# A change to a kernel

A Trainium2 kernel in raw Bass. Each change is traced through the code before it is run; then its result is given, and at the end why.

## The inputs

The reference program's inputs, by name, type and shape:

~~~text
x: float32 [16, 256, 256]
ctx_1024: float32 [16, 256, 256]
g_xattn: float32 [1]
g_ffn: float32 [1]
L0_xattn_W_kv: float32 [512, 256]
L0_xattn_b_kv: float32 [512]
L0_xattn_W_out: float32 [256, 256]
L0_xattn_b_out: float32 [256]
L0_ffn_gate_w: float32 [8, 256]
L0_ffn_w1: float32 [8, 256, 1024]
L0_ffn_w2: float32 [8, 1024, 256]
~~~

## The kernel

This version passes the check below. Parts that the changes do not touch are left out, as marked.

~~~python
from contextlib import ExitStack
import concourse.bass as bass
from concourse import mybir
def flamingo_gated_block_kernel(nc, x, ctx_in, g_xattn, g_ffn, W_kv, b_kv, W_out, b_out, gate_w, w1, w2, out):
    fp32 = mybir.dt.float32
    bf16 = mybir.dt.bfloat16
    f32r = mybir.dt.float32r
    u32 = mybir.dt.uint32
    ALU = mybir.AluOpType
    ACT = mybir.ActivationFunctionType
    AX = mybir.AxisListType
    B, T, D = x.shape
    E, _, F = w1.shape
    P = 128
    H = 16
    DK = D // H
    CAP = 2 * T // E
    G = 4
    BG = B // G
    J = T // P
    TG = BG * J
    DC = D // P
    FC = F // P
    PR = BG // 2
    START, EARLY, LATE, FIRST_ROUTING, ROUTING = (11, 11), (12, 11), (12, 13), (9, 8), (4, 12)
    HR = 8
    HV, HP = max(LATE), H - min(ROUTING)
    EPS = 1e-5
    Q = 4
    FQ = F // Q
    NT = G * TG
    NE = G * E
    LAG = 3
    XB = 6
    N0 = E + LAG
    R0 = BG * E
    R2 = J * R0
    n1 = NT - N0 + 1
    gl = G - 1
    routing = lambda s: s % TG == 2 and s > TG
    summed = lambda t: 0 < t < N0
    heads = lambda t: (START if t == 0 else FIRST_ROUTING if t == N0 - 1 else EARLY if t < N0 - 1 else
                       ROUTING if routing(t) else LATE)
    Sc_count = lambda t: t + 1 + min(t, N0 - 1)
    quarters = lambda s: [divmod(i, Q) for i in range(3 * s + (s > 0), min(3 * s + 4, Q * E) + (s == N0 - 2))] if s < N0 - 1 else []
    assert 2 * CAP == P and TG == E and BG == 4 and n1 == NE - E - 2
    x_t = x.rearrange("b (j p) c -> (b j) p c", p=P)
    c_t = ctx_in.rearrange("b (j p) c -> (b j) p c", p=P)
    o_t = out.rearrange("b (j p) c -> (b j) p c", p=P)
    out_rows = out.rearrange("b t c -> (b t) c")
    w1_q = w1.rearrange("e (c p) (q f) -> e q p c f", p=P, q=Q)
    w2_d = w2.rearrange("e (f p) d -> e p f d", p=P)
    w1x_d = nc.dram_tensor("w1_parts", [E * Q, P, 2, DC, FQ], fp32).ap()
    xn_d = [nc.dram_tensor(f"xn_scratch{g}", [TG * P, D], fp32).ap() for g in range(G)]
    es = ExitStack()
    with es:
        def sb(name, shape, dt=fp32):
            return es.enter_context(nc.sbuf_tensor(name, shape, dt))
        def sb_overlaid(first, second):
            with nc.sbuf_tensor(*first) as one:
                pass
            return one, sb(*second)
        def sem(name):
            return es.enter_context(nc.semaphore(name))
        def sems(name, k):
            return [sem(f"{name}{i}") for i in range(k)]
        ident = sb("ident", [P, P])
        minus_ident = sb("minus_ident", [P, P], f32r)
        ones_b = sb("ones_b", [3, P], bf16)
        neg_half = sb("neg_half", [P, 2])
        tanh_g = sb("tanh_g", [P, 2])
        gates = sb("gates", [P, 2])
        row_base = sb("row_base", [P, 2, PR])
        wkvT = sb("wkvT", [P, DC, 2 * D])
        woT = sb("woT", [P, DC, D])
        gwT = sb("gwT", [P, DC, E])
        bias_b = sb("bias_b", [3, 3 * D], bf16)
        xt = sb("xt", [P, XB, D])
        ct = sb("ct", [P, 2, D])
        ctT = sb("ctT", [P, DC, P])
        q = sb("q", [P, 2, D])
        kvs = sb("kvs", [P, 2, 2 * D])
        hp1, prod_v = sb_overlaid(("hp1", [P, HV * DK * DK], f32r), ("prod_v", [P, HV * DK * DK], fp32))
        prod_p = sb("prod_p", [P, HP * DK * DK])
        wrow = prod_v[:, 0:6 * D].rearrange("p (a c) -> p a c", c=D)
        bias_row = prod_v[0:1, 6 * D:9 * D]
        gwrow = prod_v[0:E, 9 * D:10 * D]
        bias_pc = prod_p[0:1, :].bitcast(bf16)[:, 0:9 * D].rearrange("o (k n) -> o k n", k=3)
        tree_a = sb("tree_a", [P, HP * DK * 8])
        tree_b = sb("tree_b", [P, HP * DK * 4])
        tree_c = sb("tree_c", [P, HP * DK * 2])
        S = sb("S", [P, H * DK])
        Sc = sb("Sc", [P, H * DK])
        Ex = sb("Ex", [P, H * DK])
        den = sb("den", [P, H])
        co = sb("co", [P, D])
        con = sb("con", [P, D])
        coT = sb("coT", [P, DC, P])
        x2 = sb("x2", [P, 2, D])
        x_junk = sb("x_junk", [P, D])
        x_sum = sb("x_sum", [P, 1])
        sum_max = sb("sum_max", [P, HR])
        x_mean = sb("x_mean", [P, 4])
        x_square = sb("x_square", [P, 1])
        x_shift = sb("x_shift", [P, 1])
        eps = sb("eps", [P, 1])
        exp_warm = sb("exp_warm", [P, 1])
        x2_sum = sb("x2_sum", [P, 1])
        x2_square = sb("x2_square", [P, 1])
        x2_mean = sb("x2_mean", [P, 2])
        x2_shift = sb("x2_shift", [P, 1])
        ve = sb("ve", [P, 2])
        rs = sb("rs", [P, 2, 2])
        xn = sb("xn", [P, 2, D])
        xnT = sb("xnT", [P, DC, P])
        lg = sb("lg", [P, J, BG, E])
        lgs = sb("lgs", [P, J, BG, E])
        pe_ = sb("pe_", [P, J, BG, E])
        gsum = sb("gsum", [P, J * BG])
        pr = sb("pr", [P, J, BG, E])
        work = sb("work", [R2, P])
        top_p = sb("top_p", [R2, CAP])
        top_i = sb("top_i", [R2, CAP], u32)
        top_f = sb("top_f", [R2, CAP])
        late_p = sb("late_p", [R0, CAP])
        late_f = sb("late_f", [R0, CAP])
        earlier = sb("earlier", [R0, CAP])
        id_gap = sb("id_gap", [R0, CAP])
        lists2 = sb("lists2", [R0, 2, 2, CAP])
        spare = sb("spare", [P, 1])
        ids = sb("ids", [P, 2, PR * E], u32)
        gts = sb("gts", [P, 2, PR * E])
        xg = sb("xg", [P, 2, PR, D])
        xin = sb("xin", [P, 2, 2, DC, BG * CAP], f32r)
        hl, hT = sb_overlaid(("hl", [P, 2, FC, BG * CAP], f32r), ("hT", [P, 2, FC, BG * CAP], fp32))
        w1in, w1s = sb_overlaid(("w1in", [P, Q, 2, DC, FQ], fp32), ("w1s", [P, Q, 2, DC, FQ], f32r))
        w2l, w2s = sb_overlaid(("w2l", [P, 2, FC, D], f32r), ("w2s", [P, 2, FC, D], fp32))
        w1raw = sb("w1raw", [P, 2, Q, DC, FQ])
        w2h = sb("w2h", [P, FC, D], f32r)
        hp0, prod_s = sb_overlaid(("hp0", [P, FC, BG * CAP], f32r), ("prod_s", [P, DK * HR * DK], fp32))
        hh = [hp0[:, :, :], hp1[:, 0:FC * BG * CAP].rearrange("p (f n) -> p f n", f=FC)]
        ys = sb("ys", [P, 2, PR, D])
        bank = [es.enter_context(nc.psum_tensor(f"bank{i}", [P, 512], fp32)) for i in range(8)]
        KV, S0, S1, HB, YB, XT = bank[0:2], bank[2], bank[3], bank[4:6], bank[6], bank[7]
        LB = HB + [XT]
        SP = YB[:, 0:HR * DK]
        rest_loaded = sem("rest_loaded")
        setup_loaded, setup_b, gates_loaded, gates_tanh = sem("setup_loaded"), sem("setup_b"), sem("gates_loaded"), sem("gates_tanh")
        ident_ready, consts_ready, base_ready = sem("ident_ready"), sem("consts_ready"), sem("base_ready")
        setup_t, setup_ev = sem("setup_t"), sem("setup_ev")
        bias_rows, bias_step, bias_moved = sem("bias_rows"), sem("bias_step"), sem("bias_moved")
        grec_ready, eps_ready, ve_set, shift_ready = sem("grec_ready"), sem("eps_ready"), sem("ve_set"), sem("shift_ready")
        shift2_ready = sem("shift2_ready")
        x_loaded, c_loaded = sems("x_loaded", XB), sems("c_loaded", 2)
        ctT_psum, ctT_ready, kv_psum, kvs_ready = sem("ctT_psum"), sem("ctT_ready"), sem("kv_psum"), sem("kvs_ready")
# ... lines 156 to 160 left out
        Sv_done, Sp_done, mx_done, Sc_ready, E_ready, den_done, rden_done = (
            sem("Sv_done"), sem("Sp_done"), sem("mx_done"), sem("Sc_ready"), sem("E_ready"), sem("den_done"), sem("rden_done"))
        cov_done, cop_done, con_ready = sem("cov_done"), sem("cop_done"), sem("con_ready")
# ... lines 164 to 183 left out
        def _(sp):
            def load_x(t):
                if t >= XB:
                    sp.wait_ge(x2_ready, t - XB + 1)
                sp.dma_start(xt[:, t % XB, :], x_t[t]).then_inc(x_loaded[t % XB], 16)
            def load_c(t):
                if t >= 2:
                    sp.wait_ge(ctT_psum, t - 1)
                sp.dma_start(ct[:, t % 2, :], c_t[t]).then_inc(c_loaded[t % 2], 16)
            def store_x2(t):
                sp.wait_ge(x2_ready, t + 1)
                sp.dma_start(o_t[t], x2[:, t % 2, :]).then_inc(x2_stored[t % 2], 16)
            def store_xn(t):
                sp.wait_ge(xn_ready, t + 1)
                sp.dma_start(xn_d[t // TG][P * (t % TG):P * (t % TG) + P, :], xn[:, t % 2, :]).then_inc(xn_stored[t % 2], 16)
            def load_w1(n, k):
                if n > 0:
                    sp.wait_ge(h_psum, Q * (n - 1) + k + 1)
                sp.dma_start(w1in[:, k], w1x_d[Q * (n % E) + k]).then_inc(w1_loaded[k], 16)
            def load_raw(e, k):
                if e > 1:
                    sp.wait_ge(low_psum, Q * (e - 2) + k + 1)
                sp.dma_start(w1raw[:, e % 2, k], w1_q[e, k]).then_inc(raw_loaded[e % 2][k], 16)
            def store_parts(e, k):
                sp.wait_ge(low_made, Q * e + k + 1)
                sp.dma_start(w1x_d[Q * e + k], w1s[:, k].bitcast(fp32)).then_inc(parts_stored[k], 16)
            def load_w2(n):
                if n >= 2:
                    sp.wait_ge(y_psum, 2 * (n - 1))
                sp.dma_start(w2s[:, n % 2, :, :], w2_d[n % E]).then_inc(w2_loaded[n % 2], 16)
# ... lines 214 to 236 left out
            for s in range(NT):
                n = s - N0
                if s + 3 < NT:
                    load_c(s + 3)
                if s == N0 - 1:
                    for k in range(Q):
                        sp.wait_ge(parts_stored[k], 16 * E)
# ... lines 244 to 247 left out
                if s + 4 < NT:
                    load_x(s + 4)
                for e, k in quarters(s)[0:1]:
                    store_parts(e, k)
                    if e + 2 < E:
                        load_raw(e + 2, k)
                if 2 <= s <= NT + 1:
                    store_xn(s - 2)
                for e, k in quarters(s)[1:]:
                    store_parts(e, k)
                    if e + 2 < E:
# ... lines 259 to 283 left out
        def _(pool):
# ... lines 285 to 300 left out
            def rsqrt(n):
                if n < NT:
                    pool.wait_ge(vex_ready, n + 1)
                if n >= 4:
                    pool.wait_ge(ve_ready, n - 3)
                if n >= 2:
                    pool.wait_ge(q_ready, min(n - 1, NT))
                if n >= 6:
                    pool.wait_ge(xn_ready, n - 5)
                pool.tensor_tensor(rs[:, n % 2, :], ve[:, :], neg_half[:, :], ALU.pow).then_inc(rs_ready, 1)
            def scores(t):
                hk = heads(t)[0]
                qi = q[:, t % 2, :].rearrange("p (h d) -> p h d", d=DK)[:, hk:H, :]
                Kv = kvs[:, t % 2, 0:D].rearrange("p (t d) -> p t d", d=DK)
                pool.wait_ge(q_ready, t + 1)
                pool.wait_ge(kvs_ready, t + 1)
                if t > 0:
                    pool.wait_ge(Sc_ready, Sc_count(t - 1))
                share(H - hk, Kv, qi, S[:, hk * DK:H * DK], 2 * t, Sp_done, 1 if t == 0 else t + 2 if routing(t) else None)
            def values(t):
                hc = heads(t)[1]
                Vv = kvs[:, t % 2, D:2 * D].rearrange("p (d t) -> p d t", t=DK)
                Ev = Ex[:, :].rearrange("p (h t) -> p h t", t=DK)[:, hc:H, :]
                pool.wait_ge(E_ready, t + 1)
                if t > 0:
                    pool.wait_ge(con_ready, t)
                share(H - hc, Vv, Ev, co[:, hc * DK:H * DK], 2 * t + 1, cop_done)
            def gather(n):
                g, e = n // E, n % E
                if e == 0:
                    pool.wait_ge(ids_ready, 2 * (g + 1))
                    for stored in xn_stored:
                        pool.wait_ge(stored, 16 * (TG // 2) * (g + 1))
                if n >= 2:
                    pool.wait_ge(xt_psum, n - 1)
                for p in range(PR):
                    pool.indirect_dma_start(out=xg[:, n % 2, p, :], out_offset=None, in_=xn_d[g][:, :],
                                            in_offset=bass.IndirectOffsetOnAxis(ap=ids[:, g % 2, p * E + e:p * E + e + 1], axis=0)
                                            ).then_inc(xg_loaded[n % 2][p], 16)
            def add_rows(n):
                g, e = n // E, n % E
                if e == 0:
                    for stored in x2_stored:
                        pool.wait_ge(stored, 16 * (TG // 2) * (g + 1))
                for p in range(PR):
                    pool.wait_ge(y_ready, 2 * n + p + 1)
                    if n > 0:
                        pool.wait_ge(added[p], 16 * n)
                    pool.indirect_dma_start(out=out_rows[:, :],
                                            out_offset=bass.IndirectOffsetOnAxis(ap=ids[:, g % 2, p * E + e:p * E + e + 1], axis=0),
                                            in_=ys[:, n % 2, p, :], in_offset=None, element_offset=g * TG * P * D,
                                            compute_op=ALU.add).then_inc(added[p], 16)
            def rows_in(s):
                m = s - E - 1
                if m >= 0 and m % E != 0 and m < NE:
                    gather(m)
            def first_rows_in(s):
                m = s - E - 2
                if m >= 0 and m % E == 0 and m < NE:
                    gather(m)
            def rows_out(s):
                if 0 <= s - N0 - 2 < NE:
                    add_rows(s - N0 - 2)
            pool.memset(neg_half[:, :], -0.5).then_inc(consts_ready, 1)
            pool.memset(ident[:, :], 0.0).then_inc(ident_ready, 1)
# ... lines 366 to 380 left out
            for s in range(NT):
                scores(s)
                if not routing(s):
                    rsqrt(s + 2)
                rows_out(s)
                first_rows_in(s)
                if not routing(s):
                    rows_in(s)
                values(s)
                if routing(s):
                    rows_in(s)
            rsqrt(NT + 2)
# ... lines 393 to 406 left out
        def _(dve):
            def wait_apart(sem, value):
                dve.wait_ge(sem, value)
                dve.memset(spare[:, :], 0.0)
            def products(heads, in0, in1, dst, n, done):
                full = [P, heads, DK, DK]
                in0, in1 = in0.unsqueeze(1).broadcast_to(full), in1.unsqueeze(2).broadcast_to(full)
                pv = prod_v[:, 0:heads * DK * DK].rearrange("p (h a b) -> p h a b", a=DK, b=DK)
                dve.tensor_tensor(pv, in0, in1, ALU.mult).then_inc(prodv_s, 1)
                dve.wait_ge(prodv_s, n + 1)
                dve.tensor_reduce(dst, prod_v[:, 0:heads * DK * DK].rearrange("p (r b) -> p r b", b=DK), axis=AX.X, op=ALU.add).then_inc(done, 1)
            def summed_products(t, half):
# ... lines 419 to 423 left out
                if half == 0:
                    dve.wait_ge(kv_psum, t + 1)
                    dve.wait_ge(q_ready, t + 1)
                    if t > 1:
                        dve.wait_ge(sums_psum, t - 1)
                else:
                    dve.wait_ge(kvs_ready, t + 1)
                dve.tensor_tensor(pv, Kp, qi, ALU.mult).then_inc(prods_ready, 1)
            def residual(t):
                dve.wait_ge(wo_psum, t + 1)
                if t >= 2:
                    dve.wait_ge(x2_stored[t % 2], 16 * (t // 2))
                dve.scalar_tensor_tensor(x2[:, t % 2, :], S0[:, 0:D], tanh_g[:, 0:1], xt[:, t % XB, :],
                                         ALU.mult, ALU.add).then_inc(x2_ready, 1)
            def tile(t):
# ... lines 439 to 442 left out
                Vp = kvp[:, D:2 * D].rearrange("p (d t) -> p d t", t=DK)
                h0 = HR if summed(t) else 0
                qi = q[:, t % 2, :].rearrange("p (h d) -> p h d", d=DK)[:, h0:hk, :]
                Ev = Ex[:, :].rearrange("p (h t) -> p h t", t=DK)
                dve.wait_ge(kvs_ready, t + 1)
                dve.wait_ge(q_ready, t + 1)
                products(hk - h0, Kp, qi, S[:, h0 * DK:hk * DK], 2 * t, Sv_done)
                if summed(t + 1):
                    summed_products(t + 1, 0)
                if routing(t):
                    choose_tokens(t // TG - 1)
                if t > 0:
                    dve.wait_ge(E_ready, t)
                Sv = S[:, :].rearrange("p (h t) -> p h t", t=DK)
                Sd = Sc[:, :].rearrange("p (h t) -> p h t", t=DK)
                if summed(t):
                    dve.wait_ge(sums_psum, t)
                    Sm = SP.rearrange("p (h t) -> p h t", t=DK)
                    dve.reduce_max(sum_max[:, :], Sm, AX.X).then_inc(mx_done, 1)
                    dve.wait_ge(mx_done, Sc_count(t) - 1)
                    dve.tensor_tensor(Sd[:, 0:HR], Sm, sum_max[:, :].unsqueeze(2).broadcast_to([P, HR, DK]),
                                      ALU.subtract).then_inc(Sc_ready, 1)
                dve.wait_ge(Sp_done, t + 1)
                dve.wait_ge(Sv_done, t + 1)
                dve.reduce_max(row_max[:, h0:H], Sv[:, h0:H], AX.X).then_inc(mx_done, 1)
                dve.wait_ge(mx_done, Sc_count(t))
                dve.tensor_tensor(Sd[:, h0:H], Sv[:, h0:H], row_max[:, h0:H].unsqueeze(2).broadcast_to([P, H - h0, DK]),
                                  ALU.subtract).then_inc(Sc_ready, 1)
                if summed(t + 1):
                    summed_products(t + 1, 1)
                if t > 0:
                    residual(t - 1)
                if routing(t):
                    routes(t // TG - 1)
                dve.wait_ge(E_ready, t + 1)
                dve.tensor_reduce(den[:, :], Ev, axis=AX.X, op=ALU.add).then_inc(den_done, 1)
                products(hc, Vp, Ev[:, 0:hc, :], co[:, 0:hc * DK], 2 * t + 1, cov_done)
                if 0 <= t - N0 + 1:
                    low_tokens(t - N0 + 1)
                if routing(t + 1):
                    gate_start(t // TG - 1)
                dve.wait_ge(den_done, t + 1)
                dve.reciprocal(row_rec, den[:, :]).then_inc(rden_done, 1)
# ... lines 486 to 490 left out
                dve.tensor_tensor(con[:, :].rearrange("p (h d) -> p h d", d=DK), co[:, :].rearrange("p (h d) -> p h d", d=DK),
                                  row_rec.unsqueeze(2).broadcast_to([P, H, DK]), ALU.mult).then_inc(con_ready, 1)
            v8 = lambda m: m[:, :, :, :].rearrange("p j b e -> p (j b) e")
            gmx, grec = KV[1][:, 2 * H:2 * H + J * BG], KV[1][:, 3 * H:3 * H + J * BG]
            bc = lambda m: m.unsqueeze(2).broadcast_to([P, J * BG, E])
            def gate_start(g):
                dve.wait_ge(lg_ready, TG * (g + 1))
                dve.reduce_max(gmx, v8(lg), AX.X).then_inc(gstep, 1)
                dve.wait_ge(gstep, 3 * g + 1)
                dve.tensor_tensor(v8(lgs), v8(lg), bc(gmx), ALU.subtract).then_inc(gstep, 1)
            def gate_probs(g):
                dve.wait_ge(gexp_ready, g + 1)
                dve.reduce_sum(gsum[:, :], v8(pe_), AX.X).then_inc(gstep, 1)
                dve.wait_ge(gstep, 3 * g + 3)
                dve.reciprocal(grec, gsum[:, :]).then_inc(grec_ready, 1)
                dve.wait_ge(grec_ready, g + 1)
                dve.tensor_tensor(v8(pr), v8(pe_), bc(grec), ALU.mult).then_inc(pr_ready, 1)
            def take_probs(g):
                dve.wait_ge(prT_psum, g + 1)
                dve.tensor_copy(work[:, :], XT[0:R2, 0:P]).then_inc(work_ready, 1)
                wait_apart(work_ready, g + 1)
                if g > 0:
                    dve.wait_ge(route_psum, g)
            def top_rounds(g, rounds):
                for r in rounds:
                    n = g * (CAP // 8) + r
                    eight = slice(8 * r, 8 * r + 8)
                    dve.max(top_p[:, eight], work[:, :]).then_inc(found8, 1)
                    wait_apart(found8, n + 1)
                    if r < CAP // 8 - 1:
                        dve.max_index(top_i[:, eight], top_p[:, eight], work[:, :])
                        dve.match_replace(work[:, :], top_p[:, eight], work[:, :], -1.0).then_inc(round_done, 1)
                    else:
                        dve.max_index(top_i[:, eight], top_p[:, eight], work[:, :]).then_inc(round_done, 1)
                    wait_apart(round_done, n + 1)
            def lists_out(g):
                twice = lambda m: m.unsqueeze(1).broadcast_to([R0, 2, CAP])
                backward = lambda m: m[:, ::-1]
                dve.tensor_copy(top_f[:, :], top_i[:, :]).then_inc(index_cast, 1)
                dve.tensor_copy(late_p[:, :], top_p[R0:R2, :]).then_inc(late_moved, 1)
# ... lines 531 to 542 left out
            def choose_tokens(g):
                take_probs(g)
                top_rounds(g, range(CAP // 8))
                lists_out(g)
# ... lines 547 to 560 left out
            def low_tokens(n):
                dve.wait_ge(xh_ready, n + 1)
                dve.tensor_tensor(xin[:, n % 2, 1].rearrange("p c n -> p (c n)"), XT[:, :],
                                  xin[:, n % 2, 0].rearrange("p c n -> p (c n)").bitcast(fp32), ALU.subtract).then_inc(xin_ready, 1)
# ... lines 565 to 603 left out
            for t in range(NT):
                tile(t)
                if routing(t + 1):
                    gate_probs(t // TG - 1)
            residual(NT - 1)
            low_tokens(n1)
# ... lines 610 to 620 left out
        def _(act):
            def copy(dst, src, done):
                act.activation(dst, src, ACT.Copy).then_inc(done, 1)
            def take_ctT(t):
                act.wait_ge(ctT_psum, t + 1)
                copy(ctT[:, :, :].rearrange("p c t -> p (c t)"), S0[:, 0:D], ctT_ready)
            def take_kv(t):
                act.wait_ge(kv_psum, t + 1)
                if summed(t):
                    act.wait_ge(prods_ready, 2 * t - 1)
                if t >= 2:
                    act.wait_ge(cop_done, t - 1)
                copy(kvs[:, t % 2, :], KV[t % 2][:, :], kvs_ready)
            def exponentials(t):
                act.wait_ge(Sc_ready, Sc_count(t))
                if t > 0:
                    act.wait_ge(cov_done, t)
                    act.wait_ge(cop_done, t)
                act.activation(Ex[:, :], Sc[:, :], ACT.Exp, scale=DK ** -0.5).then_inc(E_ready, 1)
            def take_coT(t):
                act.wait_ge(coT_psum, t + 1)
                copy(coT[:, :, :].rearrange("p c t -> p (c t)"), S1[:, 0:D], coT_ready)
            def x_stats(t):
                act.wait_ge(x_loaded[t % XB], 16 * (t // XB) + 16)
                act.activation(x_junk[:, :], xt[:, t % XB, :], ACT.Copy, accum_out=x_sum[:, :]).then_inc(x_step, 1)
                act.wait_ge(x_step, 3 * t + 1)
                act.activation(x_mean[:, t % 4:t % 4 + 1], x_sum[:, :], ACT.Copy, scale=-1.0 / D).then_inc(x_step, 1)
                act.wait_ge(x_step, 3 * t + 2)
                act.activation(x_junk[:, :], xt[:, t % XB, :], ACT.Square, bias=x_mean[:, t % 4:t % 4 + 1],
                               accum_out=x_square[:, :]).then_inc(x_step, 1)
                act.wait_ge(x_step, 3 * t + 3)
                if t > 0:
                    act.wait_ge(rs_ready, t)
                act.activation(ve[:, 0:1], x_square[:, :], ACT.Identity, bias=eps[:, :], scale=1.0 / D).then_inc(vex_ready, 1)
            def x2_stats(t):
                act.wait_ge(x2_ready, t + 1)
                act.activation(x_junk[:, :], x2[:, t % 2, :], ACT.Copy, accum_out=x2_sum[:, :]).then_inc(x2_step, 1)
                act.wait_ge(x2_step, 3 * t + 1)
                act.activation(x2_mean[:, t % 2:t % 2 + 1], x2_sum[:, :], ACT.Copy, scale=-1.0 / D).then_inc(x2_step, 1)
                act.wait_ge(x2_step, 3 * t + 2)
                act.activation(x_junk[:, :], x2[:, t % 2, :], ACT.Square, bias=x2_mean[:, t % 2:t % 2 + 1],
                               accum_out=x2_square[:, :]).then_inc(x2_step, 1)
                act.wait_ge(x2_step, 3 * t + 3)
                act.wait_ge(rs_ready, t + 4)
                act.activation(ve[:, 1:2], x2_square[:, :], ACT.Identity, bias=eps[:, :], scale=1.0 / D).then_inc(ve_ready, 1)
            def make_q(t):
                act.wait_ge(rs_ready, t + 1)
                act.activation(x_shift[:, :], x_mean[:, t % 4:t % 4 + 1], ACT.Copy, scale=rs[:, t % 2, 0:1]).then_inc(shift_ready, 1)
                act.wait_ge(shift_ready, t + 1)
                if t >= 2:
                    act.wait_ge(Sv_done, t - 1)
                    act.wait_ge(Sp_done, t - 1)
                act.activation(q[:, t % 2, :], xt[:, t % XB, :], ACT.Identity, bias=x_shift[:, :], scale=rs[:, t % 2, 0:1]).then_inc(q_ready, 1)
            def make_xn(t):
                act.wait_ge(rs_ready, t + 5)
                act.activation(x2_shift[:, :], x2_mean[:, t % 2:t % 2 + 1], ACT.Copy, scale=rs[:, t % 2, 1:2]).then_inc(shift2_ready, 1)
                act.wait_ge(shift2_ready, t + 1)
                if t >= 2:
                    act.wait_ge(xnT_psum, t - 1)
                    act.wait_ge(xn_stored[t % 2], 16 * (t // 2))
                act.activation(xn[:, t % 2, :], x2[:, t % 2, :], ACT.Identity, bias=x2_shift[:, :], scale=rs[:, t % 2, 1:2]).then_inc(xn_ready, 1)
            def take_xnT(t):
                act.wait_ge(xnT_psum, t + 1)
                copy(xnT[:, :, :].rearrange("p c t -> p (c t)"), S1[:, 0:D], xnT_ready)
            def take_logits(t):
                act.wait_ge(lg_psum, t + 1)
                i = t % TG
                copy(lg[:, i % J, i // J, :], S1[:, D:D + E], lg_ready)
            def gate_exp(g):
                act.wait_ge(gstep, 3 * g + 2)
                act.activation(pe_[:, :, :, :].rearrange("p j b e -> p (j b e)"),
                               lgs[:, :, :, :].rearrange("p j b e -> p (j b e)"), ACT.Exp).then_inc(gexp_ready, 1)
            def take_xh(n):
                act.wait_ge(xt_psum, n + 1)
                copy(xin[:, n % 2, 0].rearrange("p c n -> p (c n)"), XT[:, :], xh_ready)
            def gelu(n, k):
                act.wait_ge(h_psum, Q * n + k + 1)
                act.activation(hT[:, n % 2, 2 * k:2 * k + 2, :].rearrange("p f n -> p (f n)"), HB[k % 2][:, :], ACT.Gelu).then_inc(h_ready, 1)
            def take_y(n):
                g, e = n // E, n % E
                act.wait_ge(y_psum, 2 * n + 2)
                if e == 0:
                    act.wait_ge(gts_ready, 2 * (g + 1))
                for p in range(PR):
                    if n >= 2:
                        act.wait_ge(added[p], 16 * (n - 1))
                    act.activation(ys[:, n % 2, p, :], YB[:, D * p:D * (p + 1)], ACT.Copy,
                                   scale=gts[:, g % 2, p * E + e:p * E + e + 1]).then_inc(y_ready, 1)
            def make_high(e, k):
                act.wait_ge(raw_loaded[e % 2][k], 16 * (e // 2 + 1))
                if e > 0:
                    act.wait_ge(parts_stored[k], 16 * e)
                copy(w1s[:, k, 0], w1raw[:, e % 2, k], high_made)
            def take_low(e, k):
                act.wait_ge(low_psum, Q * e + k + 1)
                copy(w1s[:, k, 1], LB[(Q * e + k) % 3][:, :].rearrange("p (c f) -> p c f", c=DC), low_made)
            for a in range(DC):
                rows = W_kv[2 * P * a:2 * P * (a + 1), :].rearrange("(n two) c -> two n c", two=2)
                for kv in range(2):
                    act.dma_start(wrow[:, 2 * kv + a, :], rows[kv]).then_inc(setup_loaded, 16)
            take_ctT(0)
            for c in range(DC):
                act.wait_ge(setup_t, c + 1)
                src = bank[4 + 2 * c]
                act.activation(wkvT[:, c, 0:D], src[:, 0:D], ACT.Copy)
                act.activation(wkvT[:, c, D:2 * D].rearrange("p (d t) -> p t d", t=H),
                               src[:, D:2 * D].rearrange("p (t d) -> p t d", d=DK), ACT.Copy).then_inc(setup_ev, 1)
            for c in range(DC):
                act.wait_ge(setup_t, DC + c + 1)
                src = bank[5 + 2 * c]
                act.activation(woT[:, c, :], src[:, 0:D], ACT.Copy)
                act.activation(gwT[:, c, :], src[:, D:D + E], ACT.Copy).then_inc(setup_ev, 1)
            act.wait_ge(gates_loaded, 2 * 16)
            act.activation(tanh_g[:, :], gates[:, :], ACT.Tanh).then_inc(gates_tanh, 1)
            act.wait_ge(eps_ready, 1)
            act.wait_ge(ve_set, 1)
            x_stats(0)
            take_kv(0)
            make_q(0)
            take_ctT(1)
            x_stats(1)
            x_stats(2)
            make_q(1)
            for s in range(N0 - 1):
                parts = quarters(s)
                if s > 0:
                    take_coT(s - 1)
                make_high(*parts[0])
                make_high(*parts[1])
                take_kv(s + 1)
                take_low(*parts[0])
                exponentials(s)
                if s + 2 < N0:
                    make_q(s + 2)
                if s >= 2:
                    make_xn(s - 2)
                take_low(*parts[1])
                for part in parts[2:]:
                    make_high(*part)
                if s >= 1:
                    x2_stats(s - 1)
                x_stats(s + 3)
                if s >= 2:
                    take_xnT(s - 2)
                take_ctT(s + 2)
                for part in parts[2:]:
                    take_low(*part)
                if s >= 2:
                    take_logits(s - 2)
                if routing(s + 1):
                    gate_exp(s // TG - 1)
            for s in range(N0 - 1, NT):
                n = s - N0
                if routing(s):
                    if n >= 0:
                        take_ctT(s + 1)
                        gelu(n, 0)
                        gelu(n, 1)
                    take_coT(s - 1)
                    take_kv(s + 1)
                    make_xn(s - 2)
                    x_stats(s + 3)
                    make_q(s + 1)
                    act.activation(exp_warm[:, :], tanh_g[:, 0:1], ACT.Exp)
                    take_xnT(s - 2)
                    exponentials(s)
                    if n >= 0:
                        gelu(n, 2)
                        gelu(n, 3)
                    take_logits(s - 2)
                    x2_stats(s - 1)
                    if n >= 1:
                        take_y(n - 1)
                    take_xh(n + 1)
                    continue
                if s + 1 < NT:
                    take_ctT(s + 1)
                gelu(n, 0)
                gelu(n, 1)
                take_coT(s - 1)
                act.activation(exp_warm[:, :], tanh_g[:, 0:1], ACT.Exp)
                if s + 1 < NT:
                    take_kv(s + 1)
                exponentials(s)
                take_xh(n + 1)
                make_xn(s - 2)
                if s + 3 < NT:
                    x_stats(s + 3)
                if routing(s + 1):
                    make_q(s + 1)
                take_xnT(s - 2)
                gelu(n, 2)
                gelu(n, 3)
                take_logits(s - 2)
                if routing(s + 1):
                    act.activation(exp_warm[:, :], tanh_g[:, 0:1], ACT.Exp)
                    gate_exp(s // TG - 1)
                elif s + 1 < NT:
                    make_q(s + 1)
                x2_stats(s - 1)
                if n >= 1:
                    take_y(n - 1)
            n = n1 - 1
            gelu(n, 0)
            gelu(n, 1)
            take_coT(NT - 1)
            make_xn(NT - 2)
            take_xh(n + 1)
            take_xnT(NT - 2)
            x2_stats(NT - 1)
            make_xn(NT - 1)
            take_logits(NT - 2)
            take_xnT(NT - 1)
            gelu(n, 2)
            take_logits(NT - 1)
            gate_exp(gl)
            gelu(n, 3)
            take_y(n - 1)
            gelu(n + 1, 0)
            gelu(n + 1, 1)
            take_xh(n + 2)
            gelu(n + 1, 2)
            take_y(n)
            gelu(n + 1, 3)
            gelu(n + 2, 0)
            gelu(n + 2, 1)
            take_y(n + 1)
            take_xh(n + 3)
            gelu(n + 2, 2)
            gelu(n + 2, 3)
            for n in range(NE - E, NE):
                gelu(n, 0)
                gelu(n, 1)
                if n + 1 < NE:
                    take_xh(n + 1)
                gelu(n, 2)
                gelu(n, 3)
                take_y(n - 1)
            take_y(NE - 1)
        @block.tensor
        def _(pe):
            def transposes(dst, src, n):
                for c in range(n):
                    ins = pe.transpose(dst[:, P * c:P * (c + 1)], src[:, P * c:P * (c + 1)], ident[:, :])
                return ins
            def ctx_transposes(t):
                pe.wait_ge(c_loaded[t % 2], 16 * (t // 2) + 16)
                if 2 <= t <= N0:
                    pe.wait_ge(ctT_ready, t)
                    pe.wait_ge(x2_ready, t - 2)
                elif t > N0:
                    pe.wait_ge(x2_ready, t - 2)
                transposes(S0, ct[:, t % 2, :], DC).then_inc(ctT_psum, 1)
            def project_kv(t):
                pe.wait_ge(ctT_ready, t + 1)
                if 2 <= t < N0:
                    pe.wait_ge(con_ready, t - 1)
                elif t >= 2:
                    pe.wait_ge(cov_done, t - 1)
                for c in range(DC):
                    pe.matmul(KV[t % 2][:, :], ctT[:, c, :], wkvT[:, c, :], start=(c == 0), stop=False)
                if t == 0:
                    pe.wait_ge(bias_step, 5)
                    for k in range(3):
                        ins = pe.matmul(KV[0][:, :], ones_b[0:1, :], bias_pc[0:1, k, 0:2 * D], start=False, stop=(k == 2))
                    ins.then_inc(kv_psum, 1)
                    return
                if t == 1:
                    pe.wait_ge(bias_moved, 3 * 16)
                pe.matmul(KV[t % 2][:, :], ones_b[:, :], bias_b[:, 0:2 * D], start=False, stop=True).then_inc(kv_psum, 1)
            def co_transposes(t):
                pe.wait_ge(con_ready, t + 1)
                if t >= 2:
                    pe.wait_ge(lg_ready, t - 1)
                transposes(S1, con[:, :], DC).then_inc(coT_psum, 1)
            def project_out(t):
                pe.wait_ge(coT_ready, t + 1)
                for c in range(DC):
                    pe.matmul(S0[:, 0:D], coT[:, c, :], woT[:, c, :], start=(c == 0), stop=False)
                pe.matmul(S0[:, 0:D], ones_b[:, :], bias_b[:, 2 * D:3 * D], start=False, stop=True).then_inc(wo_psum, 1)
            def xn_transposes(t):
                pe.wait_ge(xn_ready, t + 1)
                if t == NT - 1:
                    pe.wait_ge(lg_ready, t)
                transposes(S1, xn[:, t % 2, :], DC).then_inc(xnT_psum, 1)
            def logits(t):
                pe.wait_ge(xnT_ready, t + 1)
                for c in range(DC):
                    ins = pe.matmul(S1[:, D:D + E], xnT[:, c, :], gwT[:, c, :], start=(c == 0), stop=(c == DC - 1))
                ins.then_inc(lg_psum, 1)
            def prob_transposes(g):
                pe.wait_ge(pr_ready, g + 1)
                pe.wait_ge(xin_ready, E * g if g < gl else n1 + 1)
                pe.transpose(XT[0:R2, 0:P], pr[:, :, :, :].rearrange("p j b e -> p (j b e)"), ident[:, :]).then_inc(prT_psum, 1)
            def route_columns(g):
                pe.wait_ge(lists_ready, 2 * (g + 1))
                pe.wait_ge(xin_ready, E * g)
                for v in range(2):
                    ins = pe.matmul(XT[:, T + R0 * v:T + R0 * (v + 1)], lists2[:, v].rearrange("r b s -> r (b s)"),
                                    ident[0:R0, 0:R0], start=True, stop=True)
                ins.then_inc(route_psum, 1)
            def token_transposes(n):
                if n >= 1:
                    pe.wait_ge(xin_ready, n)
                if n % E == 0:
                    pe.wait_ge(gts_ready, 2 * (n // E + 1))
                if n == NE - E - 1:
                    pe.wait_ge(work_ready, G)
                for p in range(PR):
                    pe.wait_ge(xg_loaded[n % 2][p], 16 * (n // 2 + 1))
                    for c in range(DC):
                        ins = pe.transpose(XT[:, D * c + P * p:D * c + P * (p + 1)], xg[:, n % 2, p, P * c:P * (c + 1)], ident[:, :])
                ins.then_inc(xt_psum, 1)
            def hidden(n, k):
                pe.wait_ge(w1_loaded[k], 16 * (n + 1))
                if k == 0:
                    pe.wait_ge(xin_ready, n + 1)
                if 4 * n + k >= 2:
                    pe.wait_ge(h_ready, 4 * n + k - 1)
                terms = [(c, w, x_) for c in range(DC) for w, x_ in ((0, 0), (0, 1), (1, 0))]
                for f in range(2):
                    for m, (c, w, x_) in enumerate(terms):
                        ins = pe.matmul(HB[k % 2][:, D * f:D * (f + 1)], w1in[:, k, w, c, P * f:P * (f + 1)].bitcast(f32r),
                                        xin[:, n % 2, x_, c, :], start=(m == 0), stop=(m == len(terms) - 1))
                ins.then_inc(h_psum, 1)
            def outputs(n, p):
                last = n >= NE - E
                m = n - (NE - E)
                if p == 0:
                    if last:
                        pe.wait_ge(hl_ready, Q * (m + 1))
                    else:
                        pe.wait_ge(w2_loaded[n % 2], 16 * (n // 2) + 16)
                        pe.wait_ge(h_ready, 4 * n + 4)
                    if n > 0:
                        pe.wait_ge(y_ready, 2 * n)
                cols = slice(P * p, P * (p + 1))
                dst = YB[:, D * p:D * (p + 1)]
                for f in range(FC):
                    if not last:
                        ins = pe.matmul(dst, hT[:, n % 2, f, cols], w2s[:, n % 2, f, :], start=(f == 0), stop=(f == FC - 1))
                        continue
                    if p == 0 and f % (FC // 2) == 0:
                        pe.wait_ge(w2l_ready, 2 * m + f // (FC // 2) + 1)
                    pe.matmul(dst, hh[n % 2][:, f, cols], w2h[:, f, :], start=(f == 0), stop=False)
                    pe.matmul(dst, hh[n % 2][:, f, cols], w2l[:, n % 2, f, :], start=False, stop=False)
                    ins = pe.matmul(dst, hl[:, n % 2, f, cols], w2h[:, f, :], start=False, stop=(f == FC - 1))
                ins.then_inc(y_psum, 1)
            def low_part(e, k):
                pe.wait_ge(high_made, Q * e + k + 1)
                i = Q * e + k
                if i >= 3:
                    pe.wait_ge(low_made, i - 2)
                pe.matmul(LB[i % 3][:, :], ident[:, :], w1raw[:, e % 2, k].rearrange("p c f -> p (c f)"), start=True, stop=False)
                pe.matmul(LB[i % 3][:, :], minus_ident[:, :], w1s[:, k, 0].rearrange("p c f -> p (c f)"),
                          start=False, stop=True).then_inc(low_psum, 1)
            def score_sums(t):
                pe.wait_ge(prods_ready, 2 * t)
                if t > 1:
                    pe.wait_ge(Sc_ready, Sc_count(t - 1))
                for d in range(DK):
                    ins = pe.matmul(SP, ident[:, :], prod_s[:, HR * DK * d:HR * DK * (d + 1)], start=(d == 0), stop=(d == DK - 1))
                ins.then_inc(sums_psum, 1)
            pe.wait_ge(ident_ready, 2)
            ctx_transposes(0)
            pe.wait_ge(setup_loaded, 4 * 16)
            for c in range(DC):
                for a in range(4):
                    ins = pe.transpose(bank[4 + 2 * c][:, P * a:P * (a + 1)], wrow[:, a, P * c:P * (c + 1)], ident[:, :])
                ins.then_inc(setup_t, 1)
            pe.wait_ge(rest_loaded, 3 * 16)
            for c in range(DC):
                cols = slice(P * c, P * (c + 1))
                for a in range(2):
                    pe.transpose(bank[5 + 2 * c][:, P * a:P * (a + 1)], wrow[:, 4 + a, cols], ident[:, :])
                pe.transpose(bank[5 + 2 * c][:, D:D + E], gwrow[:, cols], ident[0:E, 0:E]).then_inc(setup_t, 1)
            pe.wait_ge(setup_ev, DC)
            ctx_transposes(1)
            project_kv(0)
            pe.wait_ge(setup_ev, 2 * DC)
            pe.wait_ge(minus_ready, 1)
            for s in range(N0 - 1):
                parts = quarters(s)
                project_kv(s + 1)
                if s > 0:
                    co_transposes(s - 1)
                low_part(*parts[0])
                if s > 0:
                    project_out(s - 1)
                low_part(*parts[1])
                if s >= 2:
                    xn_transposes(s - 2)
                score_sums(s + 1)
                ctx_transposes(s + 2)
                for part in parts[2:]:
                    low_part(*part)
                if s >= 2:
                    logits(s - 2)
            pe.wait_ge(low_made, Q * E)
            for s in range(N0 - 1, NT):
                n = s - N0
                if n >= 0 and s + 1 < NT:
                    ctx_transposes(s + 1)
                if routing(s):
                    prob_transposes(s // TG - 1)
                if n >= 0:
                    hidden(n, 0)
                    hidden(n, 1)
                co_transposes(s - 1)
                if s + 1 < NT:
                    project_kv(s + 1)
                project_out(s - 1)
                if not routing(s):
                    token_transposes(n + 1)
                if n >= 1:
                    outputs(n - 1, 0)
                xn_transposes(s - 2)
                if n >= 0:
                    hidden(n, 2)
                if routing(s):
                    route_columns(s // TG - 1)
                if n >= 0:
                    hidden(n, 3)
                logits(s - 2)
                if n >= 1:
                    outputs(n - 1, 1)
                if routing(s):
                    token_transposes(n + 1)
            n = n1 - 1
            hidden(n, 0)
            hidden(n, 1)
            co_transposes(NT - 1)
            token_transposes(n + 1)
            project_out(NT - 1)
            xn_transposes(NT - 2)
            hidden(n, 2)
            logits(NT - 2)
            outputs(n - 1, 0)
            xn_transposes(NT - 1)
            logits(NT - 1)
            outputs(n - 1, 1)
            hidden(n, 3)
            prob_transposes(gl)
            hidden(n + 1, 0)
            hidden(n + 1, 1)
            token_transposes(n + 2)
            outputs(n, 0)
            outputs(n, 1)
            hidden(n + 1, 2)
            hidden(n + 1, 3)
            route_columns(gl)
            hidden(n + 2, 0)
            hidden(n + 2, 1)
            outputs(n + 1, 0)
            outputs(n + 1, 1)
            token_transposes(n + 3)
            hidden(n + 2, 2)
            hidden(n + 2, 3)
            for n in range(NE - E, NE):
                hidden(n, 0)
                hidden(n, 1)
                if n + 1 < NE:
                    token_transposes(n + 1)
                outputs(n - 1, 0)
                hidden(n, 2)
                hidden(n, 3)
                outputs(n - 1, 1)
            outputs(NE - 1, 0)
            outputs(NE - 1, 1)
_INS = ['x', 'ctx_1024', 'g_xattn', 'g_ffn', 'L0_xattn_W_kv', 'L0_xattn_b_kv', 'L0_xattn_W_out', 'L0_xattn_b_out',
        'L0_ffn_gate_w', 'L0_ffn_w1', 'L0_ffn_w2']
_OUTS = [((16, 256, 256), 'float32')]
def kernel(**inputs):
    import numpy as _np
    import concourse.bacc as _bacc
    from concourse import mybir as _mybir
    from concourse.bass_utils import run_bass_kernel_spmd as _run
    nc = _bacc.Bacc("TRN2", target_bir_lowering=False, num_devices=1)
    arrays, args = {}, []
    for name in _INS:
        a = _np.ascontiguousarray(inputs[name])
        arrays[f"in_{name}_dram"] = a
        args.append(nc.dram_tensor(f"in_{name}_dram", a.shape, _mybir.dt.from_np(a.dtype), kind="ExternalInput").ap())
    for i, (shape, dtype) in enumerate(_OUTS):
        dt = _mybir.dt.from_np(_np.dtype(dtype))
        args.append(nc.dram_tensor(f"out_{i}_dram", shape, dt, kind="ExternalOutput").ap())
    flamingo_gated_block_kernel(nc, *args)
    r = _run(nc, [arrays], core_ids=[0])
    got = tuple(r.results[0][f"out_{i}_dram"] for i in range(len(_OUTS)))
    return got[0]
~~~

## The check

Each version is built for the chip and then run in the instruction-level simulator with its race detector on. The run must end, and the outputs must be finite and agree with the reference within bounds. A version can fail by a data race, a semaphore race, a deadlock, NaN or inf, wrong values, a read of memory that it has not written, or a refusal by the build. The simulator fills memory that was never written with NaN and refuses most reads of bytes that still belong to an earlier tile.

## Change 1, to the kernel above

~~~diff
--- before.py
+++ after.py
@@ -22,7 +22,7 @@
     DC = D // P
     FC = F // P
     PR = BG // 2
-    START, EARLY, LATE, FIRST_ROUTING, ROUTING = (11, 11), (12, 11), (12, 13), (9, 8), (4, 12)
+    START, EARLY, LATE, FIRST_ROUTING, ROUTING = (11, 11), (12, 11), (12, 13), (4, 12), (4, 12)
     HR = 8
     HV, HP = max(LATE), H - min(ROUTING)
     EPS = 1e-5
@@ -38,11 +38,11 @@
     n1 = NT - N0 + 1
     gl = G - 1
     routing = lambda s: s % TG == 2 and s > TG
-    summed = lambda t: 0 < t < N0
+    summed = lambda t: 0 < t < N0 - 1
     heads = lambda t: (START if t == 0 else FIRST_ROUTING if t == N0 - 1 else EARLY if t < N0 - 1 else
                        ROUTING if routing(t) else LATE)
-    Sc_count = lambda t: t + 1 + min(t, N0 - 1)
-    quarters = lambda s: [divmod(i, Q) for i in range(3 * s + (s > 0), min(3 * s + 4, Q * E) + (s == N0 - 2))] if s < N0 - 1 else []
+    Sc_count = lambda t: t + 1 + min(t, N0 - 2)
+    quarters = lambda s: [divmod(i, Q) for i in range(3 * s + min(s, 2), 3 * s + 3 + min(s + 1, 2))] if s < N0 - 1 else []
     assert 2 * CAP == P and TG == E and BG == 4 and n1 == NE - E - 2
     x_t = x.rearrange("b (j p) c -> (b j) p c", p=P)
     c_t = ctx_in.rearrange("b (j p) c -> (b j) p c", p=P)
@@ -757,18 +757,18 @@
                 take_low(*parts[1])
                 for part in parts[2:]:
                     make_high(*part)
+                if s >= 2:
+                    take_xnT(s - 2)
                 if s >= 1:
                     x2_stats(s - 1)
                 x_stats(s + 3)
                 if s >= 2:
-                    take_xnT(s - 2)
+                    take_logits(s - 2)
                 take_ctT(s + 2)
+                if routing(s + 1):
+                    gate_exp(s // TG - 1)
                 for part in parts[2:]:
                     take_low(*part)
-                if s >= 2:
-                    take_logits(s - 2)
-                if routing(s + 1):
-                    gate_exp(s // TG - 1)
             for s in range(N0 - 1, NT):
                 n = s - N0
                 if routing(s):
@@ -873,7 +873,7 @@
                 transposes(S0, ct[:, t % 2, :], DC).then_inc(ctT_psum, 1)
             def project_kv(t):
                 pe.wait_ge(ctT_ready, t + 1)
-                if 2 <= t < N0:
+                if 2 <= t < N0 - 1:
                     pe.wait_ge(con_ready, t - 1)
                 elif t >= 2:
                     pe.wait_ge(cov_done, t - 1)
@@ -1010,12 +1010,13 @@
                 low_part(*parts[1])
                 if s >= 2:
                     xn_transposes(s - 2)
-                score_sums(s + 1)
+                if summed(s + 1):
+                    score_sums(s + 1)
                 ctx_transposes(s + 2)
+                if s >= 2:
+                    logits(s - 2)
                 for part in parts[2:]:
                     low_part(*part)
-                if s >= 2:
-                    logits(s - 2)
             pe.wait_ge(low_made, Q * E)
             for s in range(N0 - 1, NT):
                 n = s - N0
~~~

### Trace

1. Hunks in order.
- Constants: `FIRST_ROUTING` goes from (9, 8) to (4, 12). This touches the head split of tile N0-1.
- Lambdas: `summed` loses t = N0-1, `Sc_count` caps at N0-2, and `quarters` is redistributed. This touches semaphores Sc_ready, mx_done, prods_ready, sums_psum, and the part indices of w1s/w1raw/LB.
- ACT early loop: `take_xnT`, `take_logits` and `gate_exp` move earlier. This touches S1, lg and pe_.
- `project_kv`: the `con_ready` branch now ends at t < N0-1. This touches banks KV[0]/KV[1].
- PE early loop: `score_sums` becomes conditional and `logits` moves ahead of the last low parts. This touches SP (in YB) and S1.

2. Numbers. TG = E = 8, J = 2, DK = H = 16, NT = NE = 32, N0 = 11, Q = 4. `routing` holds at 10, 18 and 26, so the affected tile is 10.

3. Do the new heads fit? Tile 10 gives DVE 4 score heads and 12 value heads; Pool gets 12 and 4. `HV` = max(12, 13) = 13 and `HP` = 16 - 4 = 12, so prod_v and prod_p hold them. Tiles 18 and 26 already use the same pair. The body of `share` is left out.

4. Do the Sc_ready counts still match? Tile 0 gives one increment and tiles 1..9 give two each, 19 after tile 9. `Sc_count(9)` = 10 + 9 = 19. Tile 10 is now unsummed and gives one: 20, and `Sc_count(10)` = 11 + 9 = 20. mx_done follows the same numbers. In tile 9, `Sc_count(t) - 1` = 18 is the sum half. The counts agree.

5. Is every sums_psum wait met? DVE waits for `sums_psum, t` only for t = 1..9. PE now issues `score_sums(s + 1)` for s = 0..8, nine increments. In tile 9 both `summed_products(t + 1, ...)` calls vanish with `summed(10)`, and `take_kv(10)` no longer waits for `prods_ready`. Tile 10's DVE products wait for `kvs_ready, t + 1`, so ACT's copy of KV[0] precedes DVE's use. No wait is orphaned.

6. Do the quarters cover 0..31 once? s = 0: 0-3. s = 1: range(4, 8), 4-7. s = 2: range(8, 11), 8-10. s = 9: range(29, 32), 29-31. The total is 4 + 4 + 8·3 = 32, so `pe.wait_ge(low_made, Q * E)` can be met.

7. Can the earlier parts block? At s = 1, part 7 = (1, 3) needs `parts_stored[3]` at 16, from store (0, 3), which SP issues in its s = 0 trip after low_made 4. `low_part` of part 7 waits for low_made 5, from part 4, taken earlier in that ACT trip. The raw loads for e = 0 and 1 lie in lines left out; the loop issues only e + 2. In the middle, s = 5 makes 17-19, needing stores of 13-15: quarters(3) ends at 13, and quarters(4) is 14-16. SP reaches those before anything that depends on 17-19. At s = 9, 29-31 need 25-27, from quarters(7) = 23-25 and quarters(8) = 26-28. No cycle appears.

8. Does the moved logits work deadlock? At s = 9 PE issues xn_transposes(7), ctx_transposes(11), logits(7), then low_part(31). ACT issues take_xnT(7), x2_stats(8), x_stats(12), take_logits(7), take_ctT(11), gate_exp(0), take_low(31). ctx_transposes(11) waits for x2_ready 9, from `residual(8)` in tile 9, and x2_stats(8) already needs that same value. gate_exp(0) waits for gstep 2 from `gate_start(0)` in tile 9, which needs lg_ready 8, given by take_logits(7) earlier on ACT. The chain ends.

9. Is S1 still ordered? `logits` waits for `xnT_ready`, after ACT has read S1[:, 0:D]. The next `co_transposes(9)` waits for lg_ready 8. So logits(7) is read before S1 is rewritten, and bank S1 is never shared between the two engines.

10. What does the `project_kv` hunk remove? For t = 10 the wait was `pe.wait_ge(con_ready, t - 1)`, value 9, meaning con of tile 8 was complete. Now it is `pe.wait_ge(cov_done, t - 1)`, value 9, meaning only the value reduction of tile 8. PE then writes `KV[t % 2][:, :]`, all 512 columns of KV[0], the bank tile 8 used. Does DVE still use KV[0] in tile 8 after cov_done 9?

11. After `products(hc, ..., cov_done)` DVE runs `dve.reciprocal(row_rec, den[:, :])` and then the con multiply reading `row_rec`. The definition of `row_rec` falls in the lines left out of `tile`. The printed lines constrain it: the complete `sb(...)` list has no row_max or row_rec, and gmx and grec sit at `KV[1][:, 2 * H:...]` and `KV[1][:, 3 * H:...]`, skipping exactly two H-wide columns at the front. They belong to tiles 9, 17 and 25, all odd, so they lie in that tile's own KV bank. The evidence puts row_max and row_rec in columns 0..2H of KV[t % 2]. It also explains why the early branch asked for con_ready rather than cov_done.

12. Why would late tiles be safe with cov_done alone? In the loop from N0-1, PE issues `co_transposes(s - 1)`, which waits for con_ready s, before `project_kv(s + 1)`. For s = 10 that means con of tile 9 before project_kv(11). In the early loop, `project_kv(s + 1)` is first in the trip. At s = 9 project_kv(10) precedes co_transposes(8), the instruction that waits for con_ready 9.

13. Does another chain imply con of tile 8? PE at s = 8 has waited for con_ready 8 (tile 7) in co_transposes(7), prods_ready 18 and x2_ready 8 (both from tile 8 before cov), and low_made. ctT_ready 11 comes from take_ctT(10). ACT ahead of it waits for rs_ready 11, and Pool's rsqrt(10) is issued after scores(8) but before values(8). Pool's wait for con_ready 9 is in values(9), later. SP in trip 8 waits for x2_ready 7 in load_x(12). None includes con_ready 9, so nothing orders PE's write of KV[0] against DVE's reciprocal and con multiply.

14. What would the overlap be? The Trainium skill's PSUM page says that a TensorE write and a VectorE read or write of one bank and quadrant at once raise PSUM_COLLISION, even at disjoint columns. Here the columns overlap too: project_kv(10) covers the row_rec columns, so the reciprocals could also be replaced by key values.

15. Weighing. Head sizes, semaphore counts, quarters and moved ACT/PE work close. The fault is the boundary `2 <= t < N0 - 1`, which drops the con_ready wait for the last project_kv of the early loop, where no co_transposes stands ahead of it. It rests on row_rec lying in KV[t % 2], inferred from the buffer list and the gmx offset. The race detector does not need the overlap to happen in time, so an unordered pair on KV[0] is expected to be reported first. Wrong values would be only a consequence. The forecast is a data race.

Verdict before the run: it fails with a data race (chance of passing: 13 in 100).

### Result

The version failed with a data race.

~~~text
PsumBankConflict: PSUM bank conflict (core 0): PE WRITE(bank0) and the earlier DVE WRITE(bank0) both use PSUM bank 0, partitions 0-31, and nothing orders them: the earlier instruction is DVE instruction #132 and engine PE is only synchronized with DVE instructions through #131.
Prior Instruction I-2560 : DVE Reciprocal wait:S[den_done]>=9 out=[dt.float32@bank0_set+16:[[512, 128], [1, 16]]] in=[dt.float32@den_set:[[16, 128], [1, 16]]]  update:S[rden_done]++1
Current Instruction I-6416 :  PE Matmult wait:S[cov_done]>=9 out=[dt.float32@bank0_set:[[512, 128], [1, 512]]] in=[dt.float32@wkvT_set:[[1024, 128], [1, 512]], dt.float32@ctT_set:[[256, 128], [1, 128]]] start_tensor_calc=True stop_tensor_calc=False tile_size=(128, 128) tile_position=(0, 0) 
~~~

## Trying a fix

Steps 10 to 13 found this fault. The message's PE Matmult with `wait:S[cov_done]>=9` on bank0 is `project_kv(10)`; the unordered DVE instruction #132 is tile 8's Reciprocal, updating `rden_done`. The repair makes PE wait for `con_ready` 9 at t = 10.

~~~diff
--- before.py
+++ after.py
@@ -874,5 +874,5 @@
             def project_kv(t):
                 pe.wait_ge(ctT_ready, t + 1)
-                if 2 <= t < N0 - 1:
+                if 2 <= t < N0:
                     pe.wait_ge(con_ready, t - 1)
                 elif t >= 2:
~~~

`con_ready` 9 comes after tile 8's reciprocal and con multiply, so bank0 is free when `project_kv(10)` writes it. `co_transposes(8)`, next on PE, already waits for that value, and tile 8 needs nothing from PE's trip 9, so no deadlock arises. `project_kv(11)` and later calls stand behind a `co_transposes` with the matching wait. The summed counts and quarters agree. The remaining risk is a second fault in moved work or left-out lines. Chance of passing: 89 in 100.

The patched version passed the check.

The run confirms that the restored bound orders `project_kv(10)` after tile 8's con multiply, and that the remaining changes pass together; no moved line was tested alone, and the patched version was not run on a chip. The patch cures the fault. It gives up only the weaker wait at t = 10, so that matmul cannot overlap tile 8's reciprocal and con multiply. The printed code shows no second place to mend.

## Why change 1 failed

A wait must cover the last use of a bank: `cov_done` ends the value `products`, while the reciprocal and the con multiply come later. That ordering comes from the code, and the bank rule from the message and the Trainium skill's PSUM page. Before the change `2 <= t < N0` protected t = 10. A chip would be exposed too: overlapping accesses raise a hardware error and mostly drop VectorE writes; otherwise the matmul can replace the reciprocals before con reads them (not run).

The trace in hindsight. Step 10 found the dropped wait, and steps 12 and 13 decided the case. Step 11 inferred the place of `row_rec` because its definition is left out; the message confirms it for the reciprocal. The place of row_max remains an inference. Step 5's ordering of tile 10's bank use and step 3's fit of the new heads also leaned on left-out lines. The patched version keeps the head split, the counts, the quarters and the moved logits, so those doubts close for the simulator.

To carry over. When the bound of a condition that selects a wait is moved by one, check the boundary trip in the loop that really issues it. A weaker wait is safe if the waits ahead of the write on that engine, taken together, order the write after the last use of the bank, directly or through a chain of waits on other engines.
